# A change to a kernel

A Trainium2 kernel in raw Bass. Each change is traced through the code before it is run; then its result is given, and at the end why.

## The inputs

From the reference program:

~~~python
kernel_name = 'mk_macaron_d2_jaxref_r8_45e3f5'
~~~

The reference program's inputs, by name, type and shape:

~~~text
L0_attn_x: float32 [1, 1024, 256]
L0_attn_Wq: float32 [256, 256]
L0_attn_bq: float32 [256]
L0_attn_Wk: float32 [256, 256]
L0_attn_bk: float32 [256]
L0_attn_Wv: float32 [256, 256]
L0_attn_bv: float32 [256]
L0_attn_Wo: float32 [256, 256]
L0_attn_bo: float32 [256]
L0_ffn_gate_w: float32 [2, 256]
L0_ffn_w_gate: float32 [2, 1024, 256]
L0_ffn_w_up: float32 [2, 1024, 256]
L0_ffn_w_down: float32 [2, 256, 1024]
L1_attn_in_proj_w: float32 [1344, 256]
L1_attn_conv_w: float32 [768, 1, 4]
L1_attn_conv_b: float32 [768]
L1_attn_dt_bias: float32 [64]
L1_attn_A_log: float32 [64]
L1_attn_D: float32 [64]
L1_attn_norm_w: float32 [512]
L1_attn_out_proj_w: float32 [256, 512]
L1_ffn_rw1: float32 [256, 128]
L1_ffn_rw2: float32 [128, 8]
L1_ffn_w1: float32 [8, 256, 1024]
L1_ffn_b1: float32 [8, 1024]
L1_ffn_w2: float32 [8, 1024, 256]
L1_ffn_b2: float32 [8, 256]
~~~

## The kernel

This version passes the check below. Parts that the changes do not touch are left out, as marked.

~~~python
from contextlib import ExitStack
import concourse.bass as bass
from concourse import mybir
F32 = mybir.dt.float32
F16 = mybir.dt.float16
BF16 = mybir.dt.bfloat16
I32 = mybir.dt.int32
U32 = mybir.dt.uint32
ALU = mybir.AluOpType
ACT = mybir.ActivationFunctionType
AX = mybir.AxisListType
P = 128
T = 1024
D = 256
NT = T // P
KD = D // P
FF = 1024
CF = FF // P
E0, E1 = 2, 8
TOP1, TOP2 = 1, 2
NB0 = T * TOP1 // P + E0 - 1
NB1 = T * TOP2 // P + E1 - 1
BANK = 512
H0, DK = 16, 16
INTER, STATE, NH, HD = 512, 128, 64, 8
# ... lines 26 to 31 left out
        self.sem, self.base = sem, base
# ... lines 33 to 36 left out
        self.eng, self.sem, self.n = eng, sem, 0
# ... lines 38 to 43 left out
        self.tensor, self.size, self.at = tensor, size, 0
    def take(self, shape, dt, parts=P):
        n = 1
        for s in shape:
            n *= s
        width = {F32: 4, I32: 4, U32: 4, F16: 2, BF16: 2}[dt]
        size = (n * width + 31) // 32 * 32
        assert self.at + size <= self.size, ("region is full", self.at + size, self.size)
        ap = self.tensor[0:parts, self.at // 4:(self.at + size) // 4]
        if dt != F32:
            ap = ap.bitcast(dt)
        self.at += size
        ap = ap[:, 0:n]
        if len(shape) > 1:
            names = "abcd"[:len(shape)]
            ap = ap.rearrange(f"p ({' '.join(names)}) -> p {' '.join(names)}", **dict(zip(names, shape)))
        return ap
class Ctx:
# ... lines 62 to 64 left out
    def sem(self, name, total):
        if name not in self.sems:
            self.sems[name], self.counted[name] = self.stack.enter_context(self.nc.semaphore(name)), 0
        self.counted[name] += total
# ... lines 69 to 75 stand in the diff
    s_rs = c.sem("ln_rs", NT)
    s_xn = c.sem("ln_xn", NT)
    s_tps = c.sem("ln_tps", NT)
    s_hi = c.sem("ln_hi", NT)
    s_lo = c.sem("ln_lo", NT)
    X, XTh, XTl = c.X, c.XTh, c.XTl
    stats, mv, rstd = c.ln_stats, c.ln_mv, c.ln_rstd
    order, ready, combine = src["order"], src["ready"], src["combine"]
    tok = lambda t: slice(t * P, (t + 1) * P)
    def dve(eng):
        for i in range(NT + 2):
# ... lines 87 to 92 left out
            if i < NT:
# ... lines 94 to 97 left out
                eng.bn_stats(stats[:, t, :], X[:, t, :]).then_inc(s_st.sem, 1)
# ... lines 99 to 102 left out
            if 1 <= i <= NT:
                t = order[i - 1]
                eng.wait_ge(*s_rs(i))
                eng.tensor_scalar(XN[:, t, :], X[:, t, :], mv[:, t, 0:1], rstd[:, t:t + 1],
                                  ALU.subtract, ALU.mult).then_inc(s_xn.sem, 1)
    def pool(eng):
        for i, t in enumerate(order):
            eng.wait_ge(*s_ag(i + 1))
            eng.tensor_tensor(rstd[:, t:t + 1], mv[:, t, 1:2], c.ln_consts[:, 0:1], ALU.add).then_inc(s_ve.sem, 1)
            eng.wait_ge(*s_ve(i + 1))
            eng.tensor_tensor(rstd[:, t:t + 1], rstd[:, t:t + 1], c.ln_consts[:, 1:2], ALU.pow).then_inc(s_rs.sem, 1)
    def pst(i):
        return c.bank(6 + i % 2)[:, 0:D].rearrange("p (k t) -> p k t", k=KD)
    def act(eng):
# ... lines 117 to 122 stand in the diff
            if i >= 2:
                eng.wait_ge(*s_lo(i - 1))
            for k in range(KD):
                ins = eng.transpose(pst(i)[:, k, :], XN[:, order[i], k * P:(k + 1) * P], c.ident[:, :])
            ins.then_inc(s_tps.sem, 1)
    return dict(dve=dve, act=act, pe=pe, pool=pool, xn=s_xn, hi=s_hi, lo=s_lo)
def split_weights(c, jobs, stage, hi_engine=None, lo_engine=None, after=None):
    chunks = []
    for src, hi, lo in jobs:
# ... lines 132 to 136 left out
    s_in = [c.sem(("alone" if hi_engine is None else "split") + f"_in{i}", 16 * ((n + 1 - i) // 2)) for i in range(2)]
    s_hi = c.sem("split_hi", n)
    s_lo = c.sem("split_lo", n)
    def sync(eng):
        for i, (src, hi, lo, a, w) in enumerate(chunks):
            if i < 2 and after is not None:
                eng.wait_ge(*after)
            if i >= 2:
                eng.wait_ge(*s_lo(i - 1))
            eng.dma_start(stage[0:src.shape[0], i % 2, 0:w], src[:, a:a + w]).then_inc(s_in[i % 2].sem, 16)
    def hi_part(eng):
        for i, (src, hi, lo, a, w) in enumerate(chunks):
            eng.wait_ge(*s_in[i % 2](16 * (i // 2 + 1)))
# ... lines 150 to 157 left out
    def lo_step(eng, i):
        src, hi, lo, a, w = chunks[i]
# ... lines 160 to 165 left out
    def fetch(eng, i):
        src, hi, lo, a, w = chunks[i]
        eng.dma_start(stage[0:src.shape[0], i % 2, 0:w], src[:, a:a + w]).then_inc(s_in[i % 2].sem, 16)
    def begin(eng):
        if after is not None:
            eng.wait_ge(*after)
        fetch(eng, 0)
        fetch(eng, 1)
    def chunk(eng, i):
        eng.wait_ge(*s_in[i % 2](16 * (i // 2 + 1)))
        src, hi, lo, a, w = chunks[i]
        eng.tensor_copy(hi[:, a:a + w], stage[0:src.shape[0], i % 2, 0:w]).then_inc(s_hi.sem, 1)
# ... lines 178 to 182 left out
        return dict(begin=begin, chunk=chunk, done=s_lo, count=len(chunks))
# ... lines 184 to 186 left out
    return dict(progs, done=s_lo, count=len(chunks))
def first_weights(c, A, raw, router, router_raw, mats):
    s_in = [c.sem(f"split_in{i}", 16 * 4) for i in range(len(mats))]
    s_hi = c.sem("split_hi", 1 + len(mats))
    s_lo = c.sem("split_lo", 1 + len(mats))
    size = mats[0][1].shape[1]
    def sync(eng):
        for i, (src, hi, lo) in enumerate(mats):
            for j in range(4):
                at = slice(j * size // 4, (j + 1) * size // 4)
                eng.dma_start(raw[:, i, at], src[:, at]).then_inc(s_in[i].sem, 16)
# ... lines 198 to 201 left out
    def act(eng):
        for i, (src, hi, lo) in enumerate(mats):
            eng.wait_ge(*s_in[i](64))
            eng.activation(hi, raw[:, i, :], ACT.Copy).then_inc(s_hi.sem, 1)
    def dve(eng):
        for i, (src, hi, lo) in enumerate(mats):
            eng.wait_ge(*s_hi(i + 2))
            eng.tensor_tensor(lo, raw[:, i, :], hi, ALU.subtract).then_inc(s_lo.sem, 1)
# ... lines 210 to 216 stand in the diff
    lg = region.take([NT, E], F32)
    sm = region.take([NT, 3], F32)
    ex = region.take([NT, E], F32)
    cand = region.take([NT, E], F32)
    tmp = region.take([NT, E], F32)
    mk = region.take([TOPK, NT, E], F16)
# ... lines 223 to 232 left out
    before = region.take([E], F32)
    ends = region.take([E], F32)
    ebc = region.take([NB, E], F32)
    ebf = region.take([NB], F32)
    ebi = region.take([NB], I32)
    idx = region.take([NB], U32)
    spare = region.take([NB], F32)
    yidx = region.take([NB], U32)
    xg = region.take([2, D], F32)
    xgh = region.take([2, KD, P], F16)
    xgl = region.take([2, KD, P], F16)
    at = region.at
    h = region.take([2, FF], F32)
    end = region.at
    region.at = at
    oh = region.take([KT, P], F16)
    eqb = region.take([KT, NB], F32)
    idb = region.take([KT, NB], F16)
    region.at = end
    hTh = region.take([CF, P], F16)
    hTl = region.take([CF, P], F16)
    yo = region.take([2, D], F32)
    yg = [XN[:, t * TOPK:(t + 1) * TOPK, :] if (t + 1) * TOPK <= NT else
# ... lines 256 to 264 stand in the diff
    n = lambda name, total: c.sem("moe_" + name, total)
    s_hid = n("hid", 0 if gated else T // BANK)
    s_hida = n("hida", 0 if gated else T // BANK)
# ... lines 268 to 273 left out
    s_oh = n("oh", KT)
    s_eq = n("eq", 1)
    s_idb = n("idb", 1)
    s_ids = n("ids", 1)
# ... lines 278 to 289 stand in the diff
    s_hh = n("hh", 2 * NB)
    s_hl = n("hl", 2 * NB)
    s_y = n("y", NB)
# ... lines 293 to 297 left out
    s_cf = n("cf", 0 if gated else 1)
    s_cft = n("cft", 0 if gated else 1)
    s_cfc = n("cfc", 0 if gated else T // BANK)
    s_bt = n("bt", 0 if gated else NT)
    s_bts = n("bts", 0 if gated else NT)
    HALVES = T // BANK
    def pe(eng):
# ... lines 305 to 307 left out
        if gated:
            for n, t in enumerate(order):
                eng.wait_ge(*L["lo"](n + 1))
# ... lines 311 to 318 left out
        else:
            for s in range(HALVES):
                eng.wait_ge(*L["lo"]((s + 1) * NT // HALVES))
# ... lines 322 to 328 left out
            for t in range(NT):
                eng.wait_ge(*s_hida(t // (NT // HALVES) + 1))
# ... lines 331 to 343 left out
        for t in range(NT):
            out = c.bank(5)[:, NE + t * E:NE + (t + 1) * E]
            todo = [(c.before16, k, t) for k in range(TOPK)] + [(c.ones16, k, u) for u in range(t) for k in range(TOPK)]
            for i, (m, k, u) in enumerate(todo):
                ins = eng.matmul(out, m[:, :], mk[:, k, u, :], start=(i == 0), stop=(i == len(todo) - 1))
        ins.then_inc(s_rk.sem, 1)
        eng.wait_ge(*s_idb(1))
        for i in range(KT):
            eng.wait_ge(*s_oh(i + 1))
# ... lines 353 to 388 stand in the diff
        def turn_h(b, p):
            eng.wait_ge(*s_h(b + 1))
            for q in range(2):
# ... lines 392 to 395 left out
        def second(b, p, first_use=False):
# ... lines 397 to 401 left out
            for q in range(2):
                eng.wait_ge(*s_hl(2 * b + q + 1))
                for j in range(half):
                    at = bass.ds(e * (CF * D) + (q * half + j) * D, D)
                    for a, w in ((hTh, w2h), (hTh, w2l), (hTl, w2h)):
                        ins = eng.matmul(c.bank(6)[:, 0:D], a[:, q * half + j, :], w[:, at],
# ... lines 408 to 413 stand in the diff
            turn_h(b, p)
            first(b + 1, 1 - p)
            if x:
                turn_x(b + 2, p)
            second(b, p, first_use)
# ... lines 419 to 423 left out
        with eng.Fori(1, NB // 2 - 1) as i:
            step(2 * i, 0)
            step(2 * i + 1, 1)
        step(NB - 3, 0)
        step(NB - 2, 1, x=False)
# ... lines 429 to 437 stand in the diff
        L["act"](eng)
        if not gated:
            W["bias_act"](eng)
            for s in range(HALVES):
                eng.wait_ge(*s_hid(s + 1))
# ... lines 443 to 457 stand in the diff
                eng.activation(h[:, p, :], c.banks(0, 2), ACT.Silu).then_inc(s_a.sem, 1)
            else:
                eng.activation(h[:, p, :], c.banks(2 * p, 2), ACT.Gelu).then_inc(s_h.sem, 1)
        def block_h(b, p):
            for q in range(2):
# ... lines 463 to 482 stand in the diff
        over_e = lambda ap: ap.unsqueeze(2).to_broadcast([P, NT, E])
        eng.wait_ge(*s_lg(1))
        lgp = c.bank(5)[:, 0:NE].rearrange("p (t e) -> p t e", e=E)
        link(eng.tensor_reduce(sm[:, :, 0], lgp, AX.X, ALU.max))
# ... lines 487 to 490 left out
        ins = eng.tensor_tensor(mk[:, 0, :, :], cand[:, :, :], over_e(sm[:, :, 1]), ALU.is_equal)
# ... lines 492 to 523 left out
        for i in range(KT):
            eng.tensor_scalar(oh[:, i, :], c.iota_p[:, :], pcol[:, i // NT, i % NT:i % NT + 1], None, ALU.is_equal)\
                .then_inc(s_oh.sem, 1)
        link(eng.scalar_tensor_tensor(ends[:, :], nblk[:, :], float(P), before[:, :], ALU.mult, ALU.add))
        link(eng.tensor_tensor(ebc[:, :, :], c.iota_b[:, 0:NB].unsqueeze(2).to_broadcast([P, NB, E]),
# ... lines 529 to 535 stand in the diff
        eng.tensor_tensor(yidx[:, :], c.bank(3)[:, 0:NB], spare[:, :], ALU.add).then_inc(s_yi.sem, 1)
        if TOPK == 2:
            link(eng.tensor_tensor(tmp[:, :, :], mk[:, 1, :, :], ex[:, :, :], ALU.mult))
            link(eng.tensor_reduce(ssum[:, 1, :], tmp[:, :, :], AX.X, ALU.add))
# ... lines 540 to 546 stand in the diff
            link(ins)
            eng.tensor_tensor(coef[:, :, E:2 * E], t4[:, 0, :, :], t4[:, 1, :, :], ALU.add)
            for k in range(TOPK):
                ins = eng.tensor_tensor(t4[:, k, :, :], over_e(wk[:, k, :]), t4[:, k, :, :], ALU.subtract)
            link(ins)
            for k in range(TOPK):
                ins = eng.tensor_tensor(t4[:, k, :, :], t4[:, k, :, :], act_e[:, k, :].unsqueeze(1).to_broadcast([P, NT, E]), ALU.mult)
            link(ins)
            eng.tensor_tensor(coef[:, :, 0:E], t4[:, 0, :, :], t4[:, 1, :, :], ALU.add).then_inc(s_cf.sem, 1)
            W["bias_dve"](eng)
        if weights_dve is not None:
# ... lines 558 to 565 stand in the diff
            if gated:
                eng.wait_ge(*s_a(b + 1))
                eng.tensor_tensor(h[:, p, :], h[:, p, :], c.banks(2, 2), ALU.mult).then_inc(s_h.sem, 1)
# ... lines 569 to 573 left out
        def block_y(b, p, first_use=False):
            eng.wait_ge(*s_y(b + 1))
            if not first_use:
                eng.wait_ge(*s_ys[p](16 * (b // 2) if isinstance(b, int) else b * 8 - 8 * p))
            eng.tensor_copy(yo[:, p, :], c.bank(6)[:, 0:D]).then_inc(s_yo.sem, 1)
        def step(b, p, first_use=False, x=True):
            block_h(b, p)
            block_gate(b + 1, 1 - p)
            if x:
                block_x(b + 2, p)
            block_y(b, p, first_use)
# ... lines 585 to 589 left out
        with eng.Fori(1, NB // 2 - 1) as i:
            step(2 * i, 0)
            step(2 * i + 1, 1)
        step(NB - 3, 0)
        step(NB - 2, 1, x=False)
# ... lines 595 to 603 stand in the diff
        if not gated:
            eng.wait_ge(*s_bts(t + 1))
        ins = eng.scalar_tensor_tensor(c.X[:, t, :], yg[t][:, 0, :], wkh[:, 0, t:t + 1], c.X[:, t, :], ALU.mult, ALU.add)
        ins.then_inc(s_xd.sem if TOPK == 1 else s_add.sem, 1)
# ... lines 608 to 611 left out
    def pool(eng):
        L["pool"](eng)
        if not gated:
            W["bias_pool"](eng)
        eng.wait_ge(*s_eq(1))
# ... lines 617 to 648 stand in the diff
            eng.wait_ge(*s_ys[p](16 * ((NB + 1 - p) // 2)))
        rows = c.y_dram[1:1 + T * TOPK, :].rearrange("(k t p) d -> t p k d", k=TOPK, t=NT)
        for t in range(NT):
# ... lines 652 to 660 stand in the diff
    s_gz = n("gz", 2)
    s_c = n("c", 1)
    s_ct = n("ct", 1)
# ... lines 664 to 670 stand in the diff
    b2s = region.take([D], F32, parts=E1)
    def sync(eng):
        for w in after:
            eng.wait_ge(*w)
        eng.dma_start(rw2, A["rw2"]).then_inc(s_in.sem, 16)
# ... lines 676 to 695 stand in the diff
        eng.tensor_tensor(gz[:, :, :, 1], gb[:, :, :], gz[:, :, :, 0], ALU.subtract).then_inc(s_gz.sem, 1)
    def bias_pe(eng):
        eng.wait_ge(*s_gz(2))
        eng.wait_ge(*s_w2(64))
        for a in range(KD):
            for e in range(E1):
                i = 0
                for j in range(CF):
                    at = e * CF * D + j * D + a * P
                    for w in (w2_h, w2_l):
                        col = 2 * (a * E1 + e)
                        ins = eng.matmul(c.bank(6)[:, col:col + 2], w[:, at:at + P], gz[:, e, j, :], start=(i == 0), stop=(i == 2 * CF - 1))
# ... lines 708 to 727 stand in the diff
W2_COLS = E1 * CF * D + KD * (INTER + 2 * STATE + INTER + NH)
CHUNKS = 20
W2_CHUNK = 960
PAIRS = H0 // 2
HALF = NT // 2
M_PIECES = [(u, b, min(BANK, (u + 1) * P - b)) for u in range(NT) for b in range(0, (u + 1) * P, BANK)]
S_PIECES = [((0, 0),), ((1, 0), (3, 0)), ((2, 0),),
            ((0, 1),), ((1, 1),), ((2, 1),), ((3, 1),), ((4, 1),), ((5, 1), (7, 1)), ((6, 1),)]
NM, NS = len(M_PIECES), len(S_PIECES)
# ... lines 737 to 740 left out
def attention_weights(c, A, region):
    mats, jobs = {}, []
    for m, k in (("wq", KD), ("wk", KD), ("wv", KD), ("wo", 4)):
        mats[m] = tuple(region.take([k * D], F16) for _ in range(2))
        jobs.append((A[m], *mats[m]))
    return {m: tuple(x.rearrange("p (k e) -> p k e", e=D) for x in v) for m, v in mats.items()}, jobs
def attention_stage(c, src, A, region, mats, mats_ready, stage, stage_free, before_heads):
    n = lambda name, total: c.sem("att_" + name, total)
    STACKS, RING, LAG = 3, 4, 2
    VW = DK + 1
    va = region.take([NT, H0, VW], F32)
    at = region.at
    XN = region.take([NT, D], F32)
    region.at = at
# ... lines 755 to 758 left out
    at = region.at
    qk = {m: tuple(region.take([KD, T], F16) for _ in range(2)) for m in ("wq", "wk")}
    end = region.at
    region.at = at
    pt = region.take([RING, 2, BANK], F32)
    region.at = max(end, region.at)
    at = region.at
# ... lines 766 to 769 left out
    region.at = at
    maskf = region.take([4, P], F32)
    bv = region.take([D], F32)
    region.at = end
    bias = region.take([2, KD], F32)
# ... lines 775 to 781 left out
    L = layernorm_stage(c, src, XN)
# ... lines 783 to 803 left out
    s_rc = n("rc", PAIRS)
    s_nt = n("nt", PAIRS)
# ... lines 806 to 814 stand in the diff
    s_xd = c.sem("x_rows", NT)
    PROJ = [(m, e, s) for e in range(KD) for m in ("wq", "wk") for s in range(T // BANK)]
    ORDER = {"wq": (0, 0, 1), "wk": (0, 1, 0)}
    def sync(eng):
        eng.wait_ge(*src["done"](src["count"]))
        eng.dma_start(bias[:, :, :], A["bqk"].rearrange("p (a b) -> p a b", a=2)).then_inc(s_c.sem, 16)
# ... lines 821 to 829 left out
        def max_rows(p, s):
# ... lines 831 to 834 left out
            for j in range(2):
                row = qs[64 * j + MAX_ROW:64 * j + MAX_ROW + 1, p % STACKS, s * BANK:(s + 1) * BANK]
# ... lines 837 to 853 left out
    def pe(eng):
        L["pe"](eng)
        eng.wait_ge(*mats_ready)
        for j, (m, e, s) in enumerate(PROJ):
            tok = slice(s * BANK, (s + 1) * BANK)
            eng.wait_ge(*L["lo"]((s + 1) * NT // 2))
            if j >= 2:
                eng.wait_ge(*s_pl(j - 1))
            wh, wl = mats[m]
# ... lines 863 to 868 left out
        wh, wl = mats["wv"]
# ... lines 870 to 902 left out
        def scores(p, i):
# ... lines 904 to 914 left out
            for k, s in S_PIECES[i]:
                a, w = query_span(k, s)
                diag, last = a == k * P, (k, s) == S_PIECES[i][-1]
# ... lines 918 to 932 left out
        def product(p, i):
# ... lines 934 to 937 left out
            for k, s in S_PIECES[i]:
                a, w = query_span(k, s)
                last = k == S_PIECES[2 if s == 0 else NS - 1][-1][0]
# ... lines 941 to 960 left out
        wh, wl = mats["wo"]
        eng.wait_ge(*s_cl(PAIRS // 2))
        for t in range(HALF):
            i, last = 0, 3 * 4 - 1
# ... lines 965 to 991 left out
    def dve(eng):
        L["dve"](eng)
        link = c.dve_link
# ... lines 995 to 1000 left out
        eng.wait_ge(*L["lo"](NT))
# ... lines 1002 to 1005 left out
        for j, (m, e, s) in enumerate(PROJ):
# ... lines 1007 to 1009 left out
            eng.scalar_tensor_tensor(qk[m][1][:, e, tok], c.bank(j % 2), bias[:, b, e:e + 1], qk[m][0][:, e, tok],
                                     ALU.add, ALU.subtract).then_inc(s_pl.sem, 1)
        for t in range(NT):
            eng.wait_ge(*s_v(t + 1))
            eng.tensor_tensor(va[:, t, :, 0:DK], c.bank(2 + t % 2)[:, 0:D].rearrange("p (h v) -> p h v", v=DK),
                              bv[:, :].rearrange("p (h v) -> p h v", v=DK), ALU.add).then_inc(s_va.sem, 1)
# ... lines 1016 to 1092 left out
        def split_w2(h, p, first_use=False):
# ... lines 1094 to 1117 left out
    return dict(pe=pe, act=act, dve=dve, pool=pool, sync=sync, done=s_xd, count=NT,
                order=[t + HALF * h for t in range(HALF) for h in range(2)], ready=lambda i: s_xd(i + 1), combine=[],
                w2_stored=[s_ws[p](16 * CHUNKS) for p in range(2)])
# ... lines 1121 to 1137 left out
def attention_scratch():
    return dict(w2h_dram=(P, CHUNKS * W2_CHUNK, F16), w2l_dram=(P, CHUNKS * W2_CHUNK, F16), wq_dram=(3, H0 * DK, T, F16), wk_dram=(3, H0 * DK, T, F16), max_dram=(PAIRS, 2, P, 32, F16))
# ... lines 1140 to 1142 left out
LEVELS = 7
PAIRS_T = NT // 2
# ... lines 1145 to 1148 left out
def level_units(lead):
    first = [(p, k) for p in range(0, PAIRS_T, 2) for k in range(LEVELS - 1, -1, -1)]
    second = [(p, k) for p in range(1, PAIRS_T, 2) for k in range(LEVELS - 1, -1, -1)]
# ... lines 1152 to 1155 left out
def mixer_stage(c, src, A, region, region2, stage, after):
    n = lambda name, total: c.sem("mix_" + name, total)
    take, take2 = region.take, region2.take
    xt = take([NT, INTER], F32)
    wl = take([LEVELS + 1, NT, NH], F32)
# ... lines 1161 to 1168 left out
    at = region2.at
    v = take2([4, T], F32)
    region2.at = at
    XN = take2([NT, D], F32)
    region2.at = at + 4 * 4 * T
# ... lines 1174 to 1183 left out
    gl = take2([NT], F32)
# ... lines 1185 to 1187 left out
    region2.at = at
# ... lines 1189 to 1199 left out
    region2.at = max(end, region2.at)
# ... lines 1201 to 1203 left out
    L = layernorm_stage(c, src, XN)
# ... lines 1205 to 1224 left out
    s_wl = n("wl", LEVELS + 1)
# ... lines 1226 to 1268 left out
        for parts, size in (((wt_h, wt_l), MIX_W[2]), ((wx_h, wx_l), MIX_W[0]), ((wg_h, wg_l), MIX_W[1])):
# ... lines 1270 to 1395 left out
    def act(eng):
# ... lines 1397 to 1402 left out
        eng.activation(e, e, ACT.Ln, bias=1.0).then_inc(s_dl.sem, 1)
# ... lines 1404 to 1418 left out
        def turned(i):
            for q in range(2):
                eng.wait_ge(*s_tp(2 * i + q + 1))
                src = c.bank(6 + q).rearrange("p (t n) -> p t n", t=4)
# ... lines 1423 to 1465 left out
    def dve(eng):
        L["dve"](eng)
        link = c.dve_link
# ... lines 1469 to 1496 left out
        eng.tensor_reduce(gl[:, :], gd[:, :, :], AX.X, ALU.add).then_inc(s_gl.sem, 1)
        def state_x(t):
            if t == 0:
                eng.wait_ge(*s_wl(1))
# ... lines 1501 to 1504 left out
            eng.tensor_tensor(heads(x7[:, t % 2, :]), heads(xt[:, t, :]), spread(wl[:, LEVELS, t, :]), ALU.mult).then_inc(s_x7.sem, 1)
        def state(t):
# ... lines 1507 to 1510 left out
            eng.tensor_tensor(S[:, (t + 1) % 2, :], Se[:, :], c.bank(4), ALU.add).then_inc(s_s.sem, 1)
        def decayed(i):
            p, k = UNITS[i]
            t = 2 * p
            eng.wait_ge(*s_wl(LEVELS + 1 - k))
            if i >= RING:
                eng.wait_ge(*s_pu(i - RING + 1))
            eng.tensor_tensor(heads(xw[:, i % RING, 0, :]), heads(xt[:, t, :]), spread(wl[:, k, t, :]), ALU.mult).then_inc(s_xa.sem, 1)
        def base(i):
# ... lines 1520 to 1528 left out
            eng.tensor_tensor(ps, ps, spread(u), ALU.mult).then_inc(s_u.sem, 1)
        def finish(t):
# ... lines 1531 to 1535 left out
            eng.tensor_tensor(y[:, t % 2, :], acc(t), y0[:, :], ALU.add).then_inc(s_ya.sem, 1)
            eng.wait_ge(*s_sg(t + 1))
            eng.wait_ge(*s_ya(t + 1))
            eng.tensor_tensor(y[:, t % 2, :], y[:, t % 2, :], sg[:, t % 2, :], ALU.mult).then_inc(s_y.sem, 1)
# ... lines 1540 to 1571 left out
    def pool(eng):
        L["pool"](eng)
        eng.wait_ge(*s_c(16 * 6))
        eng.tensor_tensor(wo, wo, norm.unsqueeze(2).to_broadcast([P, INTER // P, D]), ALU.mult).then_inc(s_wo.sem, 1)
        eng.wait_ge(*s_a(1))
        for j, (m, k) in enumerate(TABLES):
            if m == "end":
                eng.wait_ge(*s_te(j + 1))
                eng.tensor_tensor(wl[:, k, :, :], wl[:, k, :, :], dt[:, :, :], ALU.mult).then_inc(s_wl.sem, 1)
        eng.wait_ge(*s_ge(2))
        eng.tensor_tensor(gd[:, :, :], G[:, :, :], c.ident[:, :].unsqueeze(1).to_broadcast([P, NT, P]), ALU.mult).then_inc(s_gd.sem, 1)
        eng.wait_ge(*s_gl(1))
        eng.tensor_tensor(wd[:, :, :], dt[:, :, :], gl[:, :].unsqueeze(2).to_broadcast([P, NT, NH]), ALU.mult).then_inc(s_wd.sem, 1)
        eng.wait_ge(*s_wd(1))
        eng.tensor_tensor(wd[:, :, :], wd[:, :, :], vec[:, 2, :].unsqueeze(1).to_broadcast([P, NT, NH]), ALU.add).then_inc(s_wd.sem, 1)
        def decayed(i):
# ... lines 1588 to 1594 left out
            eng.tensor_tensor(heads(xw[:, slot, 1, :]), heads(xt[:, t + 1, :]), spread(wl[:, k, t + 1, :]), ALU.mult).then_inc(s_xb.sem, 1)
        def state(t):
# ... lines 1597 to 1599 left out
            eng.tensor_tensor(heads(Se[:, :]), heads(S[:, t % 2, :]), spread(etot[:, t, :]), ALU.mult).then_inc(s_se.sem, 1)
        def diagonal(t):
            if t:
                eng.wait_ge(*s_ya(t))
            eng.tensor_tensor(heads(y0[:, :]), heads(xt[:, t, :]), spread(wd[:, t, :]), ALU.mult).then_inc(s_y0.sem, 1)
        def rstd(t):
            eng.wait_ge(*s_sq(t + 1))
            eng.tensor_tensor(ss[:, 1, t:t + 1], ss[:, 0, t:t + 1], ss[:, 3, t:t + 1], ALU.add).then_inc(s_v.sem, 1)
# ... lines 1608 to 1620 left out
    return dict(pe=pe, act=act, dve=dve, pool=pool, sync=sync, done=s_xd, count=NT,
                order=list(range(NT)), ready=lambda i: s_xd(i + 1), combine=[])
def mixer_layouts(v):
# ... lines 1624 to 1628 left out
    row = lambda x: np.tile(x.reshape(1, -1), (P, 1))
# ... lines 1630 to 1651 left out
def program(nc, A, out, stages="fafmsm"):
    with ExitStack() as stack:
        c = Ctx(nc, stack)
        psum = stack.enter_context(nc.psum_tensor("psum", [P, 8 * BANK], F32))
        c.bank = lambda i: psum[:, i * BANK:(i + 1) * BANK]
        c.banks = lambda i, n: psum[:, i * BANK:(i + n) * BANK]
        c.X = c.sb("X", [P, NT, D], F32)
        c.XTh = c.sb("XTh", [P, KD, T], F16)
        c.XTl = c.sb("XTl", [P, KD, T], F16)
        c.ident = c.sb("ident", [P, P], F32)
# ... lines 1662 to 1667 left out
        c.iota_b, c.step128, c.iota_p, c.row_ids, c.row_expert, c.row_spare = cols[2], cols[3], cols[5], cols[6], cols[7], cols[8]
# ... lines 1669 to 1673 left out
        stage = c.sb("stage", [P, 2, 1024], F32)
# ... lines 1675 to 1685 left out
        s_out = c.sem("stored", 16 * NT)
        s_link = c.sem("dve_link", 0)
        c.zeroed = s_zero(16)
        c.xn_dram = A["xn_dram"]
        c.y_dram = A["y_dram"]
        r0 = Region(mem0, size0)
        gate_h, gate_l, up_h, up_l, down_h, down_l = (r0.take([E0 * KD * FF], F16) for _ in range(6))
        rg_h, rg_l = (smallr.take([KD, E0], F16) for _ in range(2))
        r1 = Region(mem1, 4 * E1 * KD * FF)
        w1_h, w1_l = (r1.take([E1 * KD * FF], F16) for _ in range(2))
        r2 = Region(mem2, 4 * E1 * CF * D)
        w2_h, w2_l = (r2.take([E1 * CF * D], F16) for _ in range(2))
        rr_h, rr_l = (smallr.take([KD, P], F16) for _ in range(2))
        rw2 = smallr.take([E1], F32)
# ... lines 1700 to 1702 left out
        mats_r.at = mats_r.size - (3 * KD + 4) * D * 4
        mats_at = mats_r.at
        mats, mat_jobs = attention_weights(c, A, mats_r)
        raw = mem1[:, 0:3 * E0 * KD * FF].rearrange("p (i n) -> p i n", i=3)
# ... lines 1707 to 1713 stand in the diff
                               after=split0["done"](split0["count"]))
        st = dict(order=list(range(NT)), ready=lambda i: s_x[i](16), combine=[])
# ... lines 1716 to 1725 left out
        for n, kind in enumerate(stages):
            if kind == "f":
                st = moe_stage(c, st, E0, TOP1, NB0, True, W0, Region(mem2, mats_at), w1_during if n == 0 else None,
                               (lambda eng: (first["act"](eng), split0["act"](eng))) if n == 0 else None,
                               (lambda eng: (first["dve"](eng), split0["dve"](eng))) if n == 0 else None,
                               split0["sync"] if n == 0 else None)
            elif kind == "m":
# ... lines 1733 to 1749 stand in the diff
                                     w1_rest)
                w2_stored = st["w2_stored"]
# ... lines 1752 to 1756 left out
            if kind == "s" and l1_ready:
                s_back = c.sem("w2_back", 32)
                def back(eng, mixed=st["done"](st["count"])):
                    eng.wait_ge(*mixed)
                    eng.dma_start(w2_h, A["w2h_dram"][:, 0:E1 * CF * D]).then_inc(s_back.sem, 16)
                    eng.dma_start(w2_l, A["w2l_dram"][:, 0:E1 * CF * D]).then_inc(s_back.sem, 16)
                progs.append(dict(sync=back))
                W1 = dict(W1, block_ready=W1["block_ready"] + [s_back(32)])
        with nc.Block() as block:
            @block.sync
            def _(eng):
                eng.dma_start(router_raw, A["gate"]).then_inc(s_const.sem, 16)
                eng.dma_start(c.ident[:, :], A["ident"]).then_inc(s_const.sem, 16)
                eng.dma_start(iota[:, :], A["iota"]).then_inc(s_const.sem, 16)
                eng.dma_start(stage[:, 0, 0:P], A["before"]).then_inc(s_const.sem, 16)
                for t in range(NT):
                    eng.dma_start(c.X[:, t, :], A["x"][t * P:(t + 1) * P, :]).then_inc(s_x[t].sem, 16)
                eng.wait_ge(*s_z(5))
                eng.dma_start(A["xn_dram"][0:1, :], zero[0:1, :]).then_inc(s_zero.sem, 16)
# ... lines 1776 to 1778 left out
                for t in range(NT):
                    eng.wait_ge(*st["ready"](t))
                    eng.dma_start(out[t * P:(t + 1) * P, :], c.X[:, t, :]).then_inc(s_out.sem, 16)
# ... lines 1782 to 1788 left out
            def _(eng):
# ... lines 1790 to 1794 left out
                eng.tensor_copy(c.before16[:, :], stage[:, 0, 0:P]).then_inc(s_z.sem, 1)
# ... lines 1796 to 1817 left out
def layouts(v):
# ... lines 1819 to 1824 left out
    d = dict(
# ... lines 1826 to 1831 left out
        rw2=v["L1_ffn_rw2"],
        w1=v["L1_ffn_w1"].reshape(E1, KD, P, FF).transpose(2, 0, 1, 3).reshape(P, -1),
        b1row=v["L1_ffn_b1"],
        b1col=v["L1_ffn_b1"].reshape(E1, CF, P).transpose(2, 0, 1).reshape(P, -1),
        b2=v["L1_ffn_b2"],
        ident=np.eye(P, dtype=np.float32),
        before=(j[:, None] < j[None, :]).astype(np.float32),
# ... lines 1839 to 1843 left out
    w2 = v["L1_ffn_w2"].reshape(E1, CF, P, D).transpose(2, 0, 1, 3).reshape(P, -1)
    d["w2"] = np.pad(np.concatenate([w2, d.pop("mix_w")], 1), ((0, 0), (0, CHUNKS * W2_CHUNK - W2_COLS)))
# ... lines 1846 to 1852 stand in the diff
    program(nc, A, out, stages)
def kernel(**inputs):
# ... lines 1855 to 1861 left out
~~~

## The check

Each version is built for the chip and then run in the instruction-level simulator with its race detector on. The run must end, and the outputs must be finite and agree with the reference within bounds. A version can fail by a data race, a semaphore race, a deadlock, NaN or inf, wrong values, a read of memory that it has not written, or a refusal by the build. The simulator fills memory that was never written with NaN and refuses most reads of bytes that still belong to an earlier tile. The race detector takes semaphore waits and drains, with what follows from them, as order. Queue order serves between TensorE's matmuls and transposes, except in the row-tile case below; on another engine it does not order a compute instruction's write after an earlier compute instruction's read, whatever the distance. It also counts as data races, when nothing orders them, two engines on one PSUM bank and 32-partition quadrant, reads included; two matmuls from different row tiles of one tiling mode into one bank and quadrant; and two Pool instructions in which different Q7 cores both read or both write the same 16 partitions, the cores being counted from each operand's start partition. A wait on an engine's compute instruction covers its earlier compute instructions. Most reads of SBUF or PSUM bytes last written under another tensor's name are refused, padding included.

## Change 1, to the kernel above

~~~diff
--- before.py
+++ after.py
@@ -69,7 +69,7 @@
         return Count(self.sems[name], self.counted[name] - total)
     def sb(self, name, shape, dt):
         return self.stack.enter_context(self.nc.sbuf_tensor(name, shape, dt))
-def layernorm_stage(c, src, XN):
+def layernorm_stage(c, src, XN, stored=None):
     s_st = c.sem("ln_st", NT)
     s_ag = c.sem("ln_ag", NT)
     s_ve = c.sem("ln_ve", NT)
@@ -117,6 +117,8 @@
         for i in range(NT):
             eng.wait_ge(*s_tps(i + 1))
             eng.activation(XTh[:, :, tok(order[i])], pst(i), ACT.Copy).then_inc(s_hi.sem, 1)
+            if stored is not None:
+                stored(eng, order[i])
     def pe(eng):
         for i in range(NT):
             eng.wait_ge(*s_xn(i + 1))
@@ -210,7 +212,10 @@
     return dict(sync=sync, router_dve=router_dve, act=act, dve=dve, done=s_lo, count=1 + len(mats))
 def moe_stage(c, src, E, TOPK, NB, gated, W, region, meanwhile=None, weights_act=None, weights_dve=None, weights_sync=None):
     XN = region.take([NT, D], F32)
-    L = layernorm_stage(c, src, XN)
+    s_xs = c.sem("moe_xs", 16 * NT)
+    def stored(eng, t):
+        eng.dma_start(c.xn_dram[1 + t * P:1 + (t + 1) * P, :], XN[:, t, :]).then_inc(s_xs.sem, 16)
+    L = layernorm_stage(c, src, XN, stored)
     order = src["order"]
     NE = NT * E
     KT = TOPK * NT
@@ -256,9 +261,8 @@
           h[:, :, :].rearrange("p a b -> p (a b)")[:, (t * TOPK - NT) * D:((t + 1) * TOPK - NT) * D].rearrange("p (k d) -> p k d", d=D)
           for t in range(NT)]
     if not gated:
-        sel = region.take([NB], F16, parts=2 * E)
-        selb = region.take([2, P], F16, parts=2 * E)
         hid = region.take([T], F32)
+        b1x = (hid, region.take([FF], F32))
         coef = region.take([NT, 2 * E], F32)
         act_e = region.take([TOPK, E], F32)
         coefT = region.take([T], F32, parts=2 * E)
@@ -278,12 +282,14 @@
     s_idx = n("idx", 1)
     s_yi = n("yi", 1)
     s_eb = n("eb", 1)
-    s_xs = n("xs", 16 * KT)
     s_xg = [n(f"xg{i}", 16 * ((NB + 1 - i) // 2)) for i in range(2)]
     s_xt = n("xt", NB)
     s_xh = n("xh", NB)
-    s_xl = n("xl", NB if gated else 2 * NB)
+    s_xl = n("xl", NB)
     s_h1 = n("h1", NB)
+    s_pr = n("pr", 0 if gated else 1)
+    s_b1 = [n(f"b1{i}", 0 if gated else 16 * ((NB + 1 - i) // 2)) for i in range(2)]
+    s_bw = n("bw", 0 if gated else NB)
     s_a = n("a", NB if gated else 0)
     s_h = n("h", NB)
     s_ht = n("ht", 2 * NB)
@@ -353,36 +359,30 @@
             ins = eng.matmul(c.bank(3)[:, 0:NB], oh[:, i, :], idb[:, i, :], start=(i == 0), stop=(i == KT - 1))
         ins.then_inc(s_ids.sem, 1)
         if not gated:
-            eng.wait_ge(*s_cf(1))
-            for t in range(NT):
-                ins = eng.matmul(c.bank(2 + t // 4)[0:2 * E, (t % 4) * P:(t % 4 + 1) * P], coef[:, t, :], c.ident[:, :],
-                                 start=True, stop=True)
-            ins.then_inc(s_cft.sem, 1)
             W["bias_pe"](eng)
-            eng.wait_ge(*s_cfc(2))
         eng.wait_ge(*s_eb(1))
         def turn_x(b, p):
             eng.wait_ge(*s_xg[p](16 * (b // 2 + 1) if isinstance(b, int) else b * 8 + 16 - 8 * p))
             if not isinstance(b, int) or b > 0:
-                eng.wait_ge(*s_xl(b if gated else 2 * b))
+                eng.wait_ge(*s_xl(b))
             for k in range(KD):
                 ins = eng.transpose(c.bank(7)[:, k * P:(k + 1) * P], xg[:, p, k * P:(k + 1) * P], c.ident[:, :])
             ins.then_inc(s_xt.sem, 1)
         def first(b, p):
             e = eng.value_load(ebi[0:1, bass.ds(b, 1)], min_val=0, max_val=E - 1)
-            eng.wait_ge(*s_xl(b + 1 if gated else 2 * b + 2))
+            eng.wait_ge(*s_xl(b + 1))
             mats = W["first"]
-            for m, (wh, wl, row) in enumerate(mats):
+            if not gated:
+                eng.wait_ge(*s_bw(b + 1))
+            for m, (wh, wl) in enumerate(mats):
                 for s in range(FF // BANK):
                     out = c.bank(2 * m + s) if gated else c.bank(2 * p + s)
-                    i, last = 0, 3 * KD - 1 + (row is not None)
-                    if row is not None:
-                        eng.matmul(out, selb[:, p, :], row[:, s * BANK:(s + 1) * BANK], start=True, stop=False)
-                        i = 1
+                    i = 0
                     for k in range(KD):
                         at = bass.ds(e * (KD * FF) + (k * FF + s * BANK), BANK)
                         for a, w in ((xgh, wh), (xgh, wl), (xgl, wh)):
-                            ins = eng.matmul(out, a[:, p, k, :], w[:, at], start=(i == 0), stop=(i == last))
+                            ins = eng.matmul(out, a[:, p, k, :], w[:, at], start=(gated and i == 0), stop=(i == 3 * KD - 1),
+                                             skip_group_check=not gated)
                             i += 1
             ins.then_inc(s_h1.sem, 1)
         half = CF // 2
@@ -408,6 +408,11 @@
                                          start=(i == 0), stop=(i == 3 * CF - 1))
                         i += 1
             ins.then_inc(s_y.sem, 1)
+        if not gated:
+            eng.wait_ge(*s_yi(1))
+            for m in range(4):
+                ins = eng.matmul(c.bank(m), c.XTh[:, 0, 0:P], c.XTh[:, 0, 0:BANK], start=True, stop=True)
+            ins.then_inc(s_pr.sem, 1)
         for ready in W["block_ready"]:
             eng.wait_ge(*ready)
         def step(b, p, first_use=False, x=True):
@@ -429,9 +434,16 @@
         turn_h(NB - 1, 0)
         second(NB - 1, 0)
         if not gated:
+            eng.wait_ge(*s_cf(1))
+            for t in range(NT):
+                ins = eng.matmul(c.bank(2 + t // 4)[0:2 * E, (t % 4) * P:(t % 4 + 1) * P], coef[:, t, :], c.ident[:, :],
+                                 start=True, stop=True)
+            ins.then_inc(s_cft.sem, 1)
+            W["bias_turn"](eng)
+            eng.wait_ge(*s_cfc(2))
             eng.wait_ge(*W["bias_done"])
             for t in range(NT):
-                eng.matmul(c.bank(t // 2)[:, t % 2 * D:(t % 2 + 1) * D], coefT[:, t * P:(t + 1) * P], W["cb"], start=True, stop=True)\
+                eng.matmul(c.bank((0, 1, 4, 5)[t // 2])[:, t % 2 * D:(t % 2 + 1) * D], coefT[:, t * P:(t + 1) * P], W["cb"], start=True, stop=True)\
                     .then_inc(s_bt.sem, 1)
     assert NB % 2 == 1
     def act(eng):
@@ -443,15 +455,15 @@
                 eng.activation(hid[:, s * BANK:(s + 1) * BANK], c.bank(s), ACT.Gelu).then_inc(s_hida.sem, 1)
         eng.wait_ge(*s_d(1))
         eng.activation(ex[:, :, :], lg[:, :, :], ACT.Exp).then_inc(s_ex.sem, 1)
-        if not gated:
-            eng.wait_ge(*s_cft(1))
-            for s in range(HALVES):
-                eng.activation(coefT[:, s * BANK:(s + 1) * BANK], c.bank(2 + s)[0:2 * E, :], ACT.Copy).then_inc(s_cfc.sem, 1)
         if weights_act is not None:
             weights_act(eng)
         def block_x(b, p):
             eng.wait_ge(*s_xt(b + 1))
             eng.activation(xgh[:, p, :, :], c.bank(7)[:, 0:D].rearrange("p (k t) -> p k t", k=KD), ACT.Copy).then_inc(s_xh.sem, 1)
+        def bias(b, p, first_use=False):
+            eng.wait_ge(*s_b1[p](16 * (b // 2 + 1) if isinstance(b, int) else b * 8 + 16 - 8 * p))
+            eng.wait_ge(*s_pr(1)) if first_use else eng.wait_ge(*s_h(b - 1))
+            eng.activation(c.banks(2 * p, 2), b1x[p], ACT.Copy).then_inc(s_bw.sem, 1)
         def block_act(b, p):
             eng.wait_ge(*s_h1(b + 1))
             if gated:
@@ -463,20 +475,31 @@
                 eng.wait_ge(*s_ht(2 * b + q + 1))
                 eng.activation(hTh[:, q * 4:q * 4 + 4, :], c.bank(4 + q).rearrange("p (j t) -> p j t", j=4), ACT.Copy)\
                     .then_inc(s_hh.sem, 1)
-        def step(b, p, x=True):
+        def step(b, p, x=True, more=True):
             block_h(b, p)
             block_act(b + 1, 1 - p)
+            if not gated and more:
+                bias(b + 3, 1 - p)
             if x:
                 block_x(b + 2, p)
         block_x(0, 0)
         block_x(1, 1)
+        if not gated:
+            bias(0, 0, True)
+            bias(1, 1, True)
         block_act(0, 0)
+        if not gated:
+            bias(2, 0)
         with eng.Fori(0, NB // 2 - 1) as i:
             step(2 * i, 0)
             step(2 * i + 1, 1)
-        step(NB - 3, 0)
-        step(NB - 2, 1, x=False)
+        step(NB - 3, 0, more=False)
+        step(NB - 2, 1, x=False, more=False)
         block_h(NB - 1, 0)
+        if not gated:
+            eng.wait_ge(*s_cft(1))
+            for s in range(HALVES):
+                eng.activation(coefT[:, s * BANK:(s + 1) * BANK], c.bank(2 + s)[0:2 * E, :], ACT.Copy).then_inc(s_cfc.sem, 1)
     def dve(eng):
         L["dve"](eng)
         link = c.dve_link
@@ -529,7 +552,12 @@
                                ends[:, :].unsqueeze(1).to_broadcast([P, NB, E]), ALU.is_ge))
         link(eng.tensor_reduce(ebf[:, :], ebc[:, :, :], AX.X, ALU.add))
         eng.wait_ge(*s_ids(1))
-        eng.tensor_copy(idx[:, :], c.bank(3)[:, 0:NB]).then_inc(s_idx.sem, 1)
+        if TOPK == 2:
+            link(eng.tensor_scalar(spare[:, :], c.bank(3)[:, 0:NB], T + 0.5, -float(T), ALU.is_gt, ALU.mult))
+            eng.tensor_tensor(idx[:, :], c.bank(3)[:, 0:NB], spare[:, :], ALU.add).then_inc(s_idx.sem, 1)
+            eng.wait_ge(*s_idx(1))
+        else:
+            eng.tensor_copy(idx[:, :], c.bank(3)[:, 0:NB]).then_inc(s_idx.sem, 1)
         eng.tensor_scalar(ebi[:, :], ebf[:, :], float(E - 1), None, ALU.min).then_inc(s_eb.sem, 1)
         link(eng.tensor_scalar(spare[:, :], c.bank(3)[:, 0:NB], 0.0, None, ALU.is_equal))
         link(eng.scalar_tensor_tensor(spare[:, :], c.iota_b[:, 0:NB], c.row_spare[:, :], spare[:, :], ALU.add, ALU.mult))
@@ -540,7 +568,6 @@
             link(eng.tensor_tensor(wk[:, 1, :], ssum[:, 1, :], wk[:, 0, :], ALU.mult))
         link(eng.tensor_scalar(wkh[:, :, :], wk[:, :, :], 0.5, None, ALU.mult))
         if not gated:
-            link(eng.tensor_scalar(sel[:, :], ebf[0:2 * E, :], float(E - 1), c.row_expert[0:2 * E, :], ALU.min, ALU.is_equal))
             eng.tensor_scalar(act_e[:, :, :], c.bank(5)[:, 2 * NE:2 * NE + 2 * E].rearrange("p (k e) -> p k e", e=E), 0.5, None, ALU.is_gt)
             for k in range(TOPK):
                 ins = eng.tensor_tensor(t4[:, k, :, :], mk[:, k, :, :], over_e(wk[:, k, :]), ALU.mult)
@@ -558,8 +585,6 @@
             weights_dve(eng)
         def block_x(b, p):
             eng.wait_ge(*s_xh(b + 1))
-            if not gated:
-                eng.tensor_copy(selb[:, p, :], sel[:, bass.ds(b, 1)].to_broadcast([2 * E, P])).then_inc(s_xl.sem, 1)
             eng.tensor_tensor(xgl[:, p, :, :], c.bank(7)[:, 0:D].rearrange("p (k t) -> p k t", k=KD), xgh[:, p, :, :],
                               ALU.subtract).then_inc(s_xl.sem, 1)
         def block_gate(b, p):
@@ -595,9 +620,10 @@
         block_h(NB - 1, 0)
         block_y(NB - 1, 0)
         if not gated:
+            W["bias_add"](eng)
             for t in range(NT):
                 eng.wait_ge(*s_bt(t // 2 * 2 + 2))
-                eng.scalar_tensor_tensor(c.X[:, t, :], c.bank(t // 2)[:, t % 2 * D:(t % 2 + 1) * D], 0.5, c.X[:, t, :],
+                eng.scalar_tensor_tensor(c.X[:, t, :], c.bank((0, 1, 4, 5)[t // 2])[:, t % 2 * D:(t % 2 + 1) * D], 0.5, c.X[:, t, :],
                                          ALU.mult, ALU.add).then_inc(s_bts.sem, 1)
     def combine_first(eng, t):
         eng.wait_ge(*s_yg[t](16))
@@ -617,32 +643,42 @@
         eng.tensor_tensor(idb[:, :, :], eqb[:, :, :], c.row_ids[:, 0:KT].unsqueeze(2).to_broadcast([P, KT, NB]), ALU.mult)\
             .then_inc(s_idb.sem, 1)
         eng.wait_ge(*s_idx(1))
-        eng.wait_ge(*s_xs(16 * KT))
+        eng.wait_ge(*s_xs(16 * NT))
         eng.wait_ge(*c.zeroed)
         def gather(b):
             if b >= 2:
                 eng.wait_ge(*s_xt(b - 1))
-            eng.indirect_dma_start(xg[:, b % 2, :], None, c.xn_dram[0:T * TOPK + 1, :],
+            eng.indirect_dma_start(xg[:, b % 2, :], None, c.xn_dram[:, :],
                                    bass.IndirectOffsetOnAxis(ap=idx[:, b:b + 1], axis=0)).then_inc(s_xg[b % 2].sem, 16)
         def scatter(b):
             eng.wait_ge(*s_yo(b + 1))
             eng.indirect_dma_start(c.y_dram[:, :], bass.IndirectOffsetOnAxis(ap=yidx[:, b:b + 1], axis=0),
                                    yo[:, b % 2, :], None).then_inc(s_ys[b % 2].sem, 16)
+        def bias_in(b):
+            if b >= 2:
+                eng.wait_ge(*s_bw(b - 1))
+            eng.indirect_dma_start(b1x[b % 2], None, W["b1"], bass.IndirectOffsetOnAxis(ap=ebi[:, b:b + 1], axis=0))\
+                .then_inc(s_b1[b % 2].sem, 16)
         gather(0)
         gather(1)
+        if not gated:
+            eng.wait_ge(*s_eb(1))
+            bias_in(0)
+            bias_in(1)
+            bias_in(2)
+            bias_in(3)
+        gather(2)
+        gather(3)
         eng.wait_ge(*s_yi(1))
         for b in range(NB):
-            if b + 2 < NB:
-                gather(b + 2)
+            if b + 4 < NB:
+                if not gated:
+                    bias_in(b + 4)
+                gather(b + 4)
             if meanwhile is not None:
                 meanwhile(eng, b)
             scatter(b)
     def sync(eng):
-        for i, t in enumerate(order):
-            eng.wait_ge(*L["xn"](i + 1))
-            for k in range(TOPK):
-                row = 1 + k * T + t * P
-                eng.dma_start(c.xn_dram[row:row + P, :], XN[:, t, :]).then_inc(s_xs.sem, 16)
         if weights_sync is not None:
             weights_sync(eng)
         for p in range(2):
@@ -652,9 +688,7 @@
             eng.dma_start(yg[t], rows[t]).then_inc(s_yg[t].sem, 16)
     return dict(pe=pe, act=act, dve=dve, pool=pool, sync=sync, done=s_xd, count=NT, order=list(range(NT)),
                 ready=lambda i: s_xd(i + 1), combine=[combine_first, combine_second][:TOPK])
-def l1_weights(c, A, stage, w1_split, w2_stored, w1_h, w1_l, w2_h, w2_l, rr_h, rr_l, rw2, brow, cb, region, after):
-    b1l = region.take([FF], F16, parts=E1)
-    split = split_weights(c, [(A["b1row"], brow[0:E1, :], b1l)], stage, "pool", "pool")
+def l1_weights(c, A, stage, w1_split, w2_stored, w1_h, w1_l, w2_h, w2_l, rr_h, rr_l, rw2, cb, region, after):
     n = lambda name, total: c.sem("bias_" + name, total)
     s_in = n("in", 16 * 4)
     s_g = n("g", 1)
@@ -664,7 +698,6 @@
     s_cr = n("cr", 1)
     s_cb = n("cb", 1)
     s_w2 = n("w2", 16 * 2 * 2)
-    s_row = n("row", 16)
     gb = region.take([E1, CF], F32)
     gz = region.take([E1, CF, 2], F16)
     cbT = region.take([2, E1], F32)
@@ -676,20 +709,16 @@
         eng.dma_start(gb[:, :, :], A["b1col"].rearrange("p (e c) -> p e c", e=E1)).then_inc(s_in.sem, 16)
         eng.dma_start(b2s, A["b2"]).then_inc(s_in.sem, 16)
         eng.dma_start(cb[E1:2 * E1, :], A["b2"]).then_inc(s_in.sem, 16)
-        split["sync"](eng)
         for w in w2_stored:
             eng.wait_ge(*w)
         half = w2_h.shape[1] // 2
         for a in (0, half):
             for dst, src in ((w2_h, "w2h_dram"), (w2_l, "w2l_dram")):
                 eng.dma_start(dst[:, a:a + half], A[src][:, a:a + half]).then_inc(s_w2.sem, 16)
-        eng.wait_ge(*split["done"](1))
-        eng.dma_start(brow[E1:2 * E1, :], b1l).then_inc(s_row.sem, 16)
     def bias_act(eng):
         eng.wait_ge(*s_in(64))
         eng.activation(gb[:, :, :], gb[:, :, :], ACT.Gelu).then_inc(s_g.sem, 1)
     def bias_pool(eng):
-        split["pool"](eng)
         eng.wait_ge(*s_g(1))
         eng.tensor_copy(gz[:, :, :, 0], gb[:, :, :]).then_inc(s_gz.sem, 1)
         eng.wait_ge(*s_gz(1))
@@ -708,20 +737,21 @@
                         i += 1
         ins.then_inc(s_c.sem, 1)
         eng.wait_ge(*s_ct(1))
+    def bias_turn(eng):
         for a in range(KD):
             ins = eng.transpose(c.bank(7)[0:E1, a * P:(a + 1) * P], cbT[:, a, :], c.ident[:, :])
         ins.then_inc(s_cr.sem, 1)
-        eng.wait_ge(*s_cb(1))
     def bias_dve(eng):
         eng.wait_ge(*s_c(1))
         sums = c.bank(6)[:, 0:2 * KD * E1].rearrange("p (a e l) -> p a e l", a=KD, l=2)
         eng.tensor_reduce(cbT[:, :, :], sums, AX.X, ALU.add).then_inc(s_ct.sem, 1)
+    def bias_add(eng):
         eng.wait_ge(*s_cr(1))
         eng.tensor_tensor(cb[0:E1, :], c.bank(7)[0:E1, 0:D], b2s, ALU.add).then_inc(s_cb.sem, 1)
     stage_ = dict(sync=sync)
-    W = dict(r1h=rr_h, r1l=rr_l, r2=rw2, router_ready=[w1_split["done"](1), s_in(64)], first=[(w1_h, w1_l, brow)], second=(w2_h, w2_l),
-             block_ready=[w1_split["done"](w1_split["count"]), s_w2(64), s_row(16)], cb=cb,
-             bias_pe=bias_pe, bias_act=bias_act, bias_dve=bias_dve, bias_pool=bias_pool, bias_done=s_cb(1))
+    W = dict(r1h=rr_h, r1l=rr_l, r2=rw2, router_ready=[w1_split["done"](1), s_in(64)], first=[(w1_h, w1_l)], second=(w2_h, w2_l),
+             block_ready=[w1_split["done"](w1_split["count"]), s_w2(64)], cb=cb, b1=A["b1row"],
+             bias_pe=bias_pe, bias_act=bias_act, bias_dve=bias_dve, bias_pool=bias_pool, bias_turn=bias_turn, bias_add=bias_add, bias_done=s_cb(1))
     return stage_, W
 QK_ROWS = 3 * DK
 MAX_ROW = QK_ROWS
@@ -806,9 +836,9 @@
     s_cx = n("cx", PAIRS // 2)
     s_ch = n("ch", PAIRS // 2)
     s_cl = n("cl", PAIRS // 2)
-    s_wi = [n(f"wi{i}", 16 * CHUNKS // 2) for i in range(2)]
-    s_wh = n("wh", CHUNKS)
-    s_wl = n("wl", CHUNKS)
+    s_wi = [c.sem(f"alone_in{i}", 16 * CHUNKS // 2) for i in range(2)]
+    s_wh = c.sem("split_hi", CHUNKS)
+    s_wl = c.sem("split_lo", CHUNKS)
     s_ws = [n(f"ws{i}", 16 * 2 * CHUNKS // 2) for i in range(2)]
     s_xb = n("xb", NT)
     s_o = c.sem("projected", HALF)
@@ -1707,7 +1737,7 @@
         first = first_weights(c, A, raw, (flat(rg_h), flat(rg_l)), router_raw,
                               [(A["w_gate"], gate_h, gate_l), (A["w_up"], up_h, up_l), (A["w_down"], down_h, down_l)])
         split0 = split_weights(c, mat_jobs, stage, "act", "dve", after=first["done"](first["count"]))
-        W0 = dict(gh=rg_h, gl=rg_l, router_ready=[first["done"](1)], first=[(gate_h, gate_l, None), (up_h, up_l, None)],
+        W0 = dict(gh=rg_h, gl=rg_l, router_ready=[first["done"](1)], first=[(gate_h, gate_l), (up_h, up_l)],
                   second=(down_h, down_l), block_ready=[first["done"](first["count"])])
         progs = [dict(sync=first["sync"])]
         split1 = split_weights(c, [(A["rw1"], flat(rr_h), flat(rr_l)), (A["w1"], w1_h, w1_l)], stage,
@@ -1733,17 +1763,17 @@
                 if not l1_ready:
                     l1_ready = True
                     keep = Region(mem0, size0)
-                    brow = keep.take([FF], F16, parts=2 * E1)
                     cb = keep.take([D], F32, parts=2 * E1)
                     mixer_at = keep.at
-                    weights, W1 = l1_weights(c, A, stage, split1, w2_stored, w1_h, w1_l, w2_h, w2_l, rr_h, rr_l, rw2, brow, cb, keep,
+                    weights, W1 = l1_weights(c, A, stage, split1, w2_stored, w1_h, w1_l, w2_h, w2_l, rr_h, rr_l, rw2, cb, keep,
                                              [st["done"](st["count"]), split1["done"](split1["count"])])
                     progs.append(weights)
                     l1_at = keep.at
                 reg = Region(mem0, size0)
                 reg.at = l1_at
                 st = moe_stage(c, st, E1, TOP2, NB1, False, W1, reg)
-                W1 = dict(W1, bias_pe=lambda e: None, bias_act=lambda e: None, bias_dve=lambda e: None, bias_pool=lambda e: None)
+                W1 = dict(W1, bias_pe=lambda e: None, bias_act=lambda e: None, bias_dve=lambda e: None, bias_pool=lambda e: None,
+                          bias_turn=lambda e: None, bias_add=lambda e: None)
             elif kind == "a":
                 st = attention_stage(c, st, A, Region(mem2, mats_at), mats, split0["done"](split0["count"]),
                                      stage, split1["done"](split1["count"]),
@@ -1846,7 +1876,7 @@
     return {k: f(a) for k, a in d.items()}
 def build(nc, arrays, stages="fafmsm"):
     A = {k: nc.dram_tensor(f"in_{k}", a.shape, mybir.dt.from_np(a.dtype), kind="ExternalInput").ap() for k, a in arrays.items()}
-    scratch = dict(xn_dram=(TOP2 * T + 1, D, F32), y_dram=(TOP2 * T + 1 + NB1 * P, D, F32), **attention_scratch())
+    scratch = dict(xn_dram=(T + 1, D, F32), y_dram=(TOP2 * T + 1 + NB1 * P, D, F32), **attention_scratch())
     for k, (*shape, dt) in scratch.items():
         A[k] = nc.dram_tensor(k, tuple(shape), dt, kind="Internal").ap()
     out = nc.dram_tensor("out_x", (T, D), F32, kind="ExternalOutput").ap()
~~~

### Trace

1. The hunks in order.
- `layernorm_stage` gains `stored`. ACT issues a DMA of `XN[:, t, :]` to `xn_dram` on `moe_xs`, total 16*NT.
- `sel` and `selb` go; `b1x = (hid, new [FF] F32)` comes.
- Semaphores: `s_xl` becomes NB; `s_pr`, `s_b1[0..1]`, `s_bw` are new.
- PE: the coefficient turn moves after the blocks, the bias row matmul goes, `first` uses start=False when not gated, and four priming matmuls write banks 0-3. The last products use banks 0, 1, 4, 5.
- ACT: `bias` copies `b1x[p]` into banks 2p, 2p+1; `coefT` moves late.
- DVE: `idx` folds ids above T, `sel`/`selb` go, `bias_add` is late.
- Pool: `bias_in`, and gathers run four ahead. Sync loses the row stores.
- `l1_weights` loses `brow`/`b1l`; `bias_turn` and `bias_add` are split off.
- Attention's `s_wi`, `s_wh`, `s_wl` share `alone_in`, `split_hi`, `split_lo`. `xn_dram` has T+1 rows.

2. Row stores. Is XN complete when ACT issues the DMA? ACT waits `s_tps(i + 1)`; PE raised it after `s_xn(i+1)` for the same `order[i]`. Eight DMAs give 128, and Pool waits `s_xs(16 * NT)`, the whole sum. `yg` overlays XN, but sync writes it after `s_ys`, whose scatters follow Pool's wait on `s_xs`. Ordered.

3. Indices. For TOPK 2, id 1024 > 1024.5 is false and stays; 1025 becomes 1; 2048 becomes 1024; 0 stays on the zero row. All fit in 1025 rows. `spare` is read by the `idx` instruction and rewritten afterwards; `eng.wait_ge(*s_idx(1))` separates them. `yidx` still uses the unfolded bank 3, so the scatter rows keep their k.

4. Space. New: 4096 bytes for `b1x[1]`. Gone: `brow` 2048, `b1l` 2048, `sel` 64, `selb` 512, in all 4672. The late MoE region shrinks by 576 bytes.

5. Do start=False matmuls add to the bias? The Trainium skill's PSUM page says ScalarE writes leave `has_written` alone, and a matmul without `first_mm` adds only where the bit is set. The priming writes `c.bank(m)` for m 0..3 with M=128 and 512 columns, start=True, so every bit in the four banks is set. Afterwards `first` is the only printed matmul there: `turn_x` uses 7, `second` 6, ACT reads the turned h from 4 and 5. No start=True touches 0-3 until the coefficient turn. Each MoE stage that is not gated primes again. The bias is added, not overwritten.

6. Does priming collide with readers? DVE's last read of bank 3 is `yidx`, and PE waits `s_yi(1)`. Gelu of `hid` from banks 0, 1 was waited through `s_hida`. `XTh` is complete by the `lo` waits. ACT's first biases wait `s_pr(1)`. No collision.

7. Bias rotation, NB=23. `bias(0)` and `bias(1)` fill 0-1 and 2-3. After `block_act(0)`, `bias(2)` waits `s_h(1)`, Gelu 0 done, before rewriting 0-1. Step b calls `bias(b + 3, 1 - p)` waiting `s_h(b+2)`, Gelu b+1 done on the same banks. The loop has i=0..9, steps 0..19, so biases 3..22; total 23. PE's `first(b)` waits `s_bw(b+1)`. Symbolic target: b=2i+3, p=1 gives 16i+32, equal to 16(i+2); b=2i+4, p=0 gives 16i+48, equal to 16(i+3). Last, b=22: 192 = 16*12, the total. Counts match.

8. Are `b1x` buffers safe? `bias_in(b)` waits `s_bw(b-1)`, so bias b-2 has read its slot, and one DMA per semaphore is in flight. The router's reads of `hid` precede `s_lg`, DVE waited that, and Pool waits `s_eb(1)`. `ebi` is computed on all P partitions and capped at 7, so each partition takes a row of the (8, 1024) table.

9. Deadlock? Pool at `bias_in(2)` needs `bias(0)`: ACT passes `block_x(0)`, `block_x(1)` on gathers 0 and 1, already issued, plus `s_pr`, which needs nothing further of Pool. `bias_in(3)` needs `bias(1)`. Then `gather(2)` needs xt 1, `gather(3)` xt 2. PE's prologue lines are left out; its `turn_x(0)` and `turn_x(1)` need nothing of Pool beyond gathers 0 and 1. In the loop at b=5, `bias_in(9)` needs bw 8, bias 7 from ACT step 4; `gather(9)` needs xt 8, `turn_x(7)` in PE step 5, fed by gather 7 issued at b=3. The scatter at b=5 is needed first by `block_y(7)`. Last: b=18 issues 22. Gated NB=9 ends at b=4. No cycle.

10. Removed `s_cf` wait: may `turn_h(0)` overwrite bank 5 while DVE reads `act_e`? `first(0)` waits `s_xl(1)`, a DVE instruction after that read, and a wait on it covers earlier ones. `bias_dve` on bank 6 is covered by PE's `s_ct(1)`. Removing `selb` leaves one `s_xl` per block, and waits b and b+1 agree. Slot reuse of `xgl` is covered: ACT's `block_x` follows `s_h1` of the block before.

11. Tail. Banks 2, 3 had Gelu 21, banks 0, 1 Gelu 22; `turn_h(22)` waits `s_h(23)`. Banks 4, 5 are free after `s_hl(46)`. Bank 7 was read before `s_xl(23)`. PE raises `s_cft` and `s_cr`, ACT answers `s_cfc`, DVE answers `s_cb` after `block_y(22)`, whose `s_y(23)` PE has already given. DVE's bank tuple matches PE's. In the second m stage the `bias_*` calls are empty and `s_cb(1)` already holds; `cb` lies below `mixer_at`.

12. Shared attention semaphores. `split1` takes its base first, attention the next; totals 160, 20, 20 agree. Attention takes `split1["done"](split1["count"])` as `stage_free` for the same `stage` buffers. Where that wait stands is in left-out lines; the printed lines show no overlap of the increments.

13. Forecast. The riskiest access is ACT's write into banks 0-3 under start=False matmuls; `s_pr`, `s_h(b - 1)` and `s_bw(b + 1)` close it, with the bits set by priming. No fault stands; the residue is the unseen ordering in attention's split. A pass is expected.

Verdict before the run: it passes the check (chance of passing: 85 in 100).

### Result

The version passed the check. It also gave the right result on a Trainium2 chip.

## Why change 1 passed

A near version deadlocked:

~~~text
DeadlockException: Deadlock detected!
simulate(): machine quiescent with 37 timeline(s) still parked — deadlock:
  core 0 I-1076: parked on SemWait { wait: SyncWait { sync_type: semaphore, id: 126, ant_name: Some("ln_tps"), wait_mode: sem_ge_imm, wait_value: Some(33), wait_reg: None }, receive_overhead_ns: 8 }
  core 0 I-11439: parked on SemWait { wait: SyncWait { sync_type: semaphore, id: 167, ant_name: Some("moe_cfc"), wait_mode: sem_ge_imm, wait_value: Some(2), wait_reg: None }, receive_overhead_ns: 12 }
[cut]
~~~

From that version to this one:

~~~diff
--- before.py
+++ after.py
@@ -410,4 +410,5 @@
             ins.then_inc(s_y.sem, 1)
         if not gated:
+            eng.wait_ge(*s_yi(1))
             for m in range(4):
                 ins = eng.matmul(c.bank(m), c.XTh[:, 0, 0:P], c.XTh[:, 0, 0:BANK], start=True, stop=True)
@@ -496,4 +497,8 @@
         step(NB - 2, 1, x=False, more=False)
         block_h(NB - 1, 0)
+        if not gated:
+            eng.wait_ge(*s_cft(1))
+            for s in range(HALVES):
+                eng.activation(coefT[:, s * BANK:(s + 1) * BANK], c.bank(2 + s)[0:2 * E, :], ACT.Copy).then_inc(s_cfc.sem, 1)
     def dve(eng):
         L["dve"](eng)
~~~

The moved coefficient turn is the place that could most easily have broken. PE raises `s_cft`, calls `bias_turn`, then blocks on `eng.wait_ge(*s_cfc(2))`. Only ACT raises `s_cfc`, one per half of `coefT`. The change deletes ACT's early copy, so the copy must reappear after `block_h(NB - 1, 0)`, and it does: `eng.wait_ge(*s_cft(1))`, then two activations with `.then_inc(s_cfc.sem, 1)`.

The near version lacked those lines. Its message shows I-11439 parked on `moe_cfc` at 2, which is PE's wait. I-1076 is parked on `ln_tps` at 33. With `NT` = 8 and stages "fafmsm", four layernorms use 32, so 33 is the first wait of the fifth: ACT, likely, had left the first m stage for the next one without copying. PE, held at `moe_cfc`, never reaches that layernorm's transposes, and both stay parked for ever.

In the passing version ACT waits only for `s_cft`, which PE raises before its own wait, so there is no cycle. The deciding rule comes from the code: a count that is waited for needs its producer, on a path that does not depend on what the waiter does after that wait. The message confirms the failure without it.

The trace in hindsight. Step 11 decided it: "PE raises `s_cft` and `s_cr`, ACT answers `s_cfc`" is the exact handshake that the near version lacked. Steps 5 and 7 also close real risks; their counts recheck as 23 biases and 192 for the even slot, and step 4's 4672 against 4096 bytes holds. Step 9 rested on left-out lines for PE's prologue, and step 12 for where attention waits on `stage_free`. The pass settles both for the simulator, and the correct chip result agrees.

To carry over. When a handshake between two engines is moved to another point of their programs, check that the waiting side's answer was moved on the other engine too, with the same count, before that engine enters its next stage.
